# A change to a kernel

A Trainium2 kernel in Tile. Each change is traced through the code before it is run; then its result is given, and at the end why.

## The inputs

From the reference program:

~~~python
kernel_name = 'mk_adaln_ffn_d2_seqx_r8_82e8f0'
~~~

The reference program's inputs, by name, type and shape:

~~~text
x: float32 [8, 128, 512]
itok_B_0_7: int32 [8]
itok_B_3_7: int32 [8]
L0_cond_W: float32 [512, 512]
L0_cond_Wr: float32 [8, 512]
L0_cond_A: float32 [8, 16, 512]
L0_cond_B: float32 [8, 512, 16]
L0_ffn_qweight_gu: uint32 [64, 2752]
L0_ffn_qzeros_gu: uint32 [4, 344]
L0_ffn_scales_gu: float32 [4, 2752]
L0_ffn_g_idx_gu: int32 [512]
L0_ffn_qweight_down: uint32 [172, 512]
L0_ffn_qzeros_down: uint32 [10, 64]
L0_ffn_scales_down: float32 [10, 512]
L0_ffn_g_idx_down: int32 [1376]
L1_cond_weight: float32 [8, 512, 512]
L1_ffn_ln_w: float32 [512]
L1_ffn_gate_w: float32 [1792, 512]
L1_ffn_up_w: float32 [1792, 512]
L1_ffn_down_w: float32 [512, 1792]
~~~

## The kernel

This version passes the check below.

~~~python
from contextlib import ExitStack
import numpy as np
import concourse.bacc as bacc
import concourse.bass as bass
import concourse.tile as tile
from concourse import mybir
from concourse._compat import with_exitstack
from concourse.bass_utils import run_bass_kernel_spmd
from concourse.masks import make_identity
F32 = mybir.dt.float32
F32R = mybir.dt.float32r
I32 = mybir.dt.int32
U32 = mybir.dt.uint32
AF = mybir.ActivationFunctionType
ALU = mybir.AluOpType
P = 128
B, T, D = 8, 128, 512
NT = B * T
TB = 512
NTB = NT // TB
KC = D // P
E, R = 8, 16
LANG_BIAS = 5.0
SCALING = 2.0
RMS_EPS = 1e-5
INTER0 = 1376
NW = INTER0 // 8
NREM = NW - P
NREMF = 8 * NREM
NJ0 = 11
CH0 = [P] * 10 + [NREMF - 2 * P]
GROUPS0 = [(0, 4), (4, 8), (8, 11)]
NG_GU = 4
NG_D = 10
INTER1 = 1792
NJ1 = INTER1 // P
BLOCKS1 = [(0, 4), (4, 8), (8, 11), (11, 14)]
EPS = 2.0**-12
HSCALE = 1.0 - 2.0**-13
def rem_pieces(jj, width):
    at = 0
    while at < width:
        s, r = divmod(P * jj + at, NREM)
        n = min(NREM - r, width - at)
        yield s, r, r + n, at
        at += n
@with_exitstack
def adaln_ffn_kernel(ctx: ExitStack, tc: tile.TileContext, a, out):
    nc = tc.nc
    const = ctx.enter_context(tc.tile_pool(name="const", bufs=1, side="left"))
    work = ctx.enter_context(tc.tile_pool(name="work", bufs=3, side="left"))
    psum = ctx.enter_context(tc.tile_pool(name="psum", bufs=8, space=bass.MemoryType.PSUM))
    def bank(name):
        return psum.tile([P, 512], F32, tag="ps", name=name)
    xT = const.tile([P, KC, NT], F32, name="xT")
    aT = const.tile([P, KC, NT], F32, name="aT")
    gu_stack, wd_stack, cond_stack = ExitStack(), ExitStack(), ExitStack()
    gup = gu_stack.enter_context(tc.tile_pool(name="gup", bufs=1, side="left"))
    wdp = wd_stack.enter_context(tc.tile_pool(name="wdp", bufs=1, side="right"))
    cp = cond_stack.enter_context(tc.tile_pool(name="cond", bufs=1, side="right"))
    def split(x, hld, scaled=False):
        hi, lo, di = hld
        nc.scalar.activation(hi, x, AF.Copy, scale=HSCALE)
        low = x if scaled else lo.bitcast(F32)
        nc.gpsimd.tensor_tensor(x if scaled else lo, x, hi.bitcast(F32), ALU.subtract)
        if scaled:
            nc.scalar.activation(lo, x, AF.Copy, scale=1.0 / EPS)
        nc.vector.scalar_tensor_tensor(di, low, -1.0 / EPS, hi.bitcast(F32), ALU.mult, ALU.add)
    def products(banks, pairs):
        b0, b1 = banks
        n = len(pairs)
        for i, (w, r) in enumerate(pairs):
            nc.tensor.matmul(b0, lhsT=w[0], rhs=r[0], start=(i == 0), stop=False)
        for i, (w, r) in enumerate(pairs):
            nc.tensor.matmul(b1, lhsT=w[2], rhs=r[2], start=(i == 0), stop=(i == n - 1))
        for i, (w, r) in enumerate(pairs):
            nc.tensor.matmul(b0, lhsT=w[1], rhs=r[1], start=False, stop=(i == n - 1))
    def joined(out, banks, tmp, add=None):
        nc.scalar.activation(tmp, banks[1], AF.Copy, scale=-EPS)
        if add is not None:
            nc.gpsimd.tensor_tensor(tmp, tmp, add, ALU.add)
        nc.vector.scalar_tensor_tensor(out, banks[0], 1.0 + EPS, tmp, ALU.mult, ALU.add)
    g_idx = const.tile([P, KC + NJ0], I32, name="g_idx")
    nc.sync.dma_start(out=g_idx[:, :KC], in_=a["g_idx_gu"])
    nc.sync.dma_start(out=g_idx[:, KC:], in_=a["g_idx_d"])
    ids = const.tile([P, 2, B], I32, name="ids")
    nc.sync.dma_start(out=ids[:, 0, :], in_=a["ids0"].partition_broadcast(P))
    nc.sync.dma_start(out=ids[:, 1, :], in_=a["ids1"].partition_broadcast(P))
    wrT = cp.tile([P, KC, E], F32, name="wrT")
    nc.sync.dma_start(out=wrT, in_=a["WrT"])
    xsrc = a["xT"].rearrange("(c p) t -> p c t", p=P)
    aTw = cp.tile([P, KC, E * R], F32, name="aTw")
    wT = cp.tile([P, KC, D], F32, name="wT")
    bT = cp.tile([P, D], F32, name="bT")
    for c in range(KC):
        (nc.sync, nc.scalar)[c % 2].dma_start(out=xT[:, c, :], in_=xsrc[:, c, :])
    nc.scalar.dma_start(out=aTw, in_=a["AT"])
    nc.scalar.dma_start(out=wT, in_=a["WT"])
    nc.scalar.dma_start(out=bT, in_=a["BT"])
    qw = gup.tile([P, 2 * INTER0], U32, name="qw")
    nc.sync.dma_start(out=qw[0:64, :], in_=a["qw_gu"])
    nc.scalar.dma_start(out=qw[64:128, :], in_=a["qw_gu"])
    qwd = wdp.tile([P, D], U32, name="qwd")
    nc.sync.dma_start(out=qwd, in_=a["qw_d"][0:P, :])
    qwdr = wdp.tile([P, 3, D], U32, name="qwdr")
    nc.sync.dma_start(
        out=qwdr[:, 0:2, :], in_=a["qw_d_rem"][0 : 2 * P, :].rearrange("(j p) o -> p j o", p=P)
    )
    nc.sync.dma_start(out=qwdr[: CH0[10], 2, :], in_=a["qw_d_rem"][2 * P :, :])
    shr = wdp.tile([P, 3], U32, name="shr")
    nc.sync.dma_start(out=shr, in_=a["rem_shifts"])
    ln_w = const.tile([P, KC], F32, name="ln_w")
    nc.sync.dma_start(out=ln_w, in_=a["ln_w"])
    iota_p = const.tile([P, 1], I32, name="iota_p")
    nc.gpsimd.iota(iota_p, pattern=[[0, 1]], base=0, channel_multiplier=1)
    iota_e = const.tile([P, E], I32, name="iota_e")
    nc.gpsimd.iota(iota_e, pattern=[[1, E]], base=0, channel_multiplier=0)
    ident = const.tile([P, P], F32, name="ident")
    make_identity(nc, ident)
    eps = const.tile([P, 1], F32, name="eps")
    nc.gpsimd.memset(eps, RMS_EPS)
    def in_range(dst, src, n, name):
        wrap = const.tile(list(src.shape), F32, name=f"wrap_{name}")
        nc.vector.tensor_scalar(wrap, src, 0.0, float(n), ALU.is_lt, ALU.mult)
        nc.vector.tensor_tensor(wrap, wrap, src, ALU.add)
        nc.vector.tensor_scalar(dst, wrap, 0.0, float(n - 1), ALU.max, ALU.min)
    idx = const.tile([P, KC + NJ0], I32, name="idx")
    in_range(idx[:, :KC], g_idx[:, :KC], NG_GU, "gu")
    in_range(idx[:, KC:], g_idx[:, KC:], NG_D, "d")
    lora = const.tile([P, B], F32, name="lora")
    in_range(lora, ids[:, 1, :], E, "l1")
    row1 = const.tile([P, B], I32, name="row1")
    nc.vector.scalar_tensor_tensor(
        row1, lora, float(P), iota_p.to_broadcast([P, B]), ALU.mult, ALU.add
    )
    def gather(dst, table, at, n=P):
        nc.gpsimd.indirect_dma_start(
            out=dst,
            out_offset=None,
            in_=table,
            in_offset=bass.IndirectOffsetOnAxis(ap=at[:n, :], axis=0),
        )
    sg, qz = {}, gup.tile([P, KC, 2 * NW], U32, name="qz")
    def gather_scales(g):
        j0, j1 = GROUPS0[g]
        n = 2 * sum(CH0[j0:j1])
        sg[g] = gup.tile([P, KC, 1024], F32, tag="sg", bufs=2, name=f"sg{g}")
        for c in range(KC):
            gather(sg[g][:, c, :n], a[f"sc_gu{g}"], idx[:, c : c + 1])
    for c in range(KC):
        gather(qz[:, c, :], a["qz_gu"], idx[:, c : c + 1])
    gather_scales(0)
    gather_scales(1)
    wd = wdp.tile([P, NJ0, D], F32, name="wd")
    qzd = wdp.tile([P, NJ0, D // 8], U32, name="qzd")
    for k in range(NJ0):
        gather(qzd[: CH0[k], k, :], a["qz_d"], idx[:, KC + k : KC + k + 1], CH0[k])
        gather(wd[: CH0[k], k, :], a["sc_d"], idx[:, KC + k : KC + k + 1], CH0[k])
    pl = bank("logits")
    for b in range(B):
        for c in range(KC):
            nc.tensor.matmul(
                pl[:, b * E : (b + 1) * E],
                lhsT=xT[:, c, b * T : (b + 1) * T],
                rhs=wrT[:, c, :],
                start=(c == 0),
                stop=(c == KC - 1),
            )
    ebc = iota_e[:, None, :].to_broadcast([P, B, E])
    logits = cp.tile([P, B, E], F32, name="logits_sb")
    nc.vector.tensor_tensor(
        logits, ids[:, 0, :, None].to_broadcast([P, B, E]), ebc, ALU.is_equal
    )
    nc.vector.scalar_tensor_tensor(
        logits.rearrange("p b e -> p (b e)"),
        logits.rearrange("p b e -> p (b e)"),
        LANG_BIAS,
        pl[:, : B * E],
        ALU.mult,
        ALU.add,
    )
    top = cp.tile([P, B, 8], F32, name="top")
    topi = cp.tile([P, B, 8], U32, name="topi")
    for b in range(B):
        nc.vector.max(top[:, b, :], logits[:, b, :])
        nc.vector.max_index(topi[:, b, :], top[:, b, :], logits[:, b, :])
    w = cp.tile([P, 2, B, 1], F32, name="w")
    dif = cp.tile([P, B, 1], F32, name="dif")
    ex = cp.tile([P, B, 1], F32, name="ex")
    nc.vector.tensor_tensor(dif, top[:, :, 1:2], top[:, :, 0:1], ALU.subtract)
    nc.scalar.activation(ex, dif, AF.Exp)
    nc.vector.tensor_scalar(dif, ex, 1.0, None, ALU.add)
    nc.vector.reciprocal(dif, dif)
    nc.vector.tensor_scalar(w[:, 0], dif, SCALING, None, ALU.mult)
    nc.vector.tensor_tensor(w[:, 1], w[:, 0], ex, ALU.mult)
    gates = cp.tile([P, B, E], F32, name="gates")
    second = cp.tile([P, B, E], F32, name="second")
    for n, g in enumerate((gates, second)):
        nc.vector.tensor_tensor(g, topi[:, :, n : n + 1].to_broadcast([P, B, E]), ebc, ALU.is_equal)
        nc.vector.tensor_tensor(g, g, w[:, n].to_broadcast([P, B, E]), ALU.mult)
    nc.vector.tensor_tensor(gates, gates, second, ALU.add)
    gx = cp.tile([P, B * E, R], F32, name="gx")
    nc.vector.tensor_copy(
        gx, gates.rearrange("p b e -> p (b e)")[:, :, None].to_broadcast([P, B * E, R])
    )
    for tb in range(NTB):
        cols = slice(tb * TB, (tb + 1) * TB)
        ph = bank("h")
        for c in range(KC):
            nc.tensor.matmul(
                ph, lhsT=aTw[:, c, :], rhs=xT[:, c, cols], start=(c == 0), stop=(c == KC - 1)
            )
        base = []
        for m in range(KC):
            pb = bank("base")
            base.append(pb)
            for c in range(KC):
                nc.tensor.matmul(
                    pb, lhsT=wT[:, c, m * P : (m + 1) * P], rhs=xT[:, c, cols], start=(c == 0), stop=False
                )
        pg = bank("gT")
        for i in range(TB // T):
            b = tb * (TB // T) + i
            nc.tensor.transpose(
                pg[:, i * T : (i + 1) * T],
                gx[:, b * E : (b + 1) * E, :].rearrange("p e r -> p (e r)"),
                ident,
            )
        gT = cp.tile([P, TB], F32, tag="gT", bufs=2, name="gT_sb")
        nc.scalar.copy(gT, pg)
        hg = cp.tile([P, TB], F32, tag="hg", bufs=2, name="hg")
        nc.vector.tensor_tensor(hg, gT, ph, ALU.mult)
        for m in range(KC):
            nc.tensor.matmul(
                base[m], lhsT=bT[:, m * P : (m + 1) * P], rhs=hg, start=False, stop=True
            )
            nc.scalar.copy(aT[:, m, cols], base[m])
    cond_stack.close()
    nc.vector.tensor_scalar(qw[64:128, :], qw[64:128, :], 4, None, ALU.logical_shift_right)
    def nibble(dst, src, s):
        nc.vector.tensor_scalar(dst, src, 4 * s, 15, ALU.logical_shift_right, ALU.bitwise_and)
    def gate_up_weights(j):
        n = CH0[j]
        at = 2 * P * j
        wq = gup.tile([P, KC, 2 * n], U32, tag="wq", bufs=2, name="wq")
        zq = gup.tile([P, KC, 2 * n], U32, tag="zq", bufs=2, name="zq")
        wf = gup.tile([P, KC, 2 * n], F32, tag="wf", bufs=3, name="wf")
        for c in range(KC):
            nibble(wq[:, c, :], qw[:, at : at + 2 * n], 2 * c)
        if j < 8:
            nibble(zq, qz[:, :, : 2 * P], j)
        else:
            zv = zq.rearrange("p c (h n) -> p c h n", h=2)
            rem = qz[:, :, 2 * P :].rearrange("p c (h r) -> p c h r", h=2)
            for s, r0, r1, col in rem_pieces(j - 8, n):
                nibble(zv[:, :, :, col : col + r1 - r0], rem[:, :, :, r0:r1], s)
        nc.vector.scalar_tensor_tensor(wf, wq, 1.0, zq, ALU.subtract, ALU.subtract)
        g = next(i for i, (j0, j1) in enumerate(GROUPS0) if j0 <= j < j1)
        off = 2 * P * (j - GROUPS0[g][0])
        nc.vector.tensor_tensor(wf, wf, sg[g][:, :, off : off + 2 * n], ALU.mult)
        return wf
    def down_weights(k0, k1):
        n = CH0[k0]
        nk = k1 - k0
        wq = gup.tile([P, nk, D], U32, tag="wq", bufs=2, name="wqd")
        zq = gup.tile([P, nk, D], U32, tag="zq", bufs=2, name="zqd")
        t = gup.tile([P, nk, D], F32, tag="td", name="td")
        for k in range(k0, k1):
            if k < 8:
                nibble(wq[:, k - k0, :], qwd, k)
            else:
                nc.vector.tensor_tensor(
                    wq[:n, k - k0, :],
                    qwdr[:n, k - 8, :],
                    shr[:n, k - 8 : k - 7].to_broadcast([n, D]),
                    ALU.logical_shift_right,
                )
        if k0 >= 8:
            nc.vector.tensor_scalar(wq[:n], wq[:n], 15, None, ALU.bitwise_and)
        zv = zq.rearrange("p k (o s) -> p k o s", s=8)
        for s in range(8):
            nibble(zv[:n, :, :, s], qzd[:n, k0:k1, :], s)
        nc.vector.scalar_tensor_tensor(t[:n], wq[:n], 1.0, zq[:n], ALU.subtract, ALU.subtract)
        nc.vector.tensor_tensor(wd[:n, k0:k1, :], t[:n], wd[:n, k0:k1, :], ALU.mult)
    hp = wd_stack.enter_context(tc.tile_pool(name="h0", bufs=1, side="right"))
    h0 = hp.tile([P, NJ0, NT], F32, name="h0")
    def gate_up(wt, n, rhs, dst):
        for tb in range(NTB):
            cols = slice(tb * TB, (tb + 1) * TB)
            pg, pu = bank("gate"), bank("up")
            for half, ps in enumerate((pg, pu)):
                for c in range(KC):
                    nc.tensor.matmul(
                        ps[:n, :],
                        lhsT=wt[:, c, half * n : (half + 1) * n],
                        rhs=rhs[:, c, cols],
                        start=(c == 0),
                        stop=(c == KC - 1),
                    )
            s = work.tile([P, TB], F32, tag="t0", bufs=2, name="silu")
            nc.scalar.activation(s[:n, :], pg[:n, :], AF.Silu)
            nc.vector.tensor_tensor(dst[:n, cols], s[:n, :], pu[:n, :], ALU.mult)
    AHEAD = 2
    ready = {j: gate_up_weights(j) for j in range(AHEAD)}
    down_blocks = [(0, 2), (2, 4), (4, 6), (6, 8), (8, 10), (10, 11)]
    for j in range(NJ0):
        if j + AHEAD < NJ0:
            if j + AHEAD == GROUPS0[1][0]:
                gather_scales(2)
            ready[j + AHEAD] = gate_up_weights(j + AHEAD)
        gate_up(ready.pop(j), CH0[j], aT, h0[:, j, :])
        if 3 <= j < 3 + len(down_blocks):
            down_weights(*down_blocks[j - 3])
    gu_stack.close()
    l1 = ctx.enter_context(tc.tile_pool(name="l1", bufs=1, side="left"))
    ad_stack = ExitStack()
    ad = ad_stack.enter_context(tc.tile_pool(name="ad", bufs=1, side="left"))
    w1s, wgus = {}, {}
    def load_w1(b):
        w1s[b] = ad.tile([P, KC * D], F32, tag="w1", bufs=3, name="w1")
        gather(w1s[b], a["w1"], row1[:, b : b + 1])
    def load_wgu(j):
        wgus[j] = l1.tile([P, KC, 2 * P], F32, tag="wgu", bufs=2, name="wgu")
        nc.sync.dma_start(out=wgus[j], in_=a["wgu1"][j])
    for b in range(3):
        load_w1(b)
    nx3 = [l1.tile([P, KC, NT], F32R, name=f"nx{i}") for i in range(3)]
    for j in range(2):
        load_wgu(j)
    for tb in range(NTB):
        cols = slice(tb * TB, (tb + 1) * TB)
        for m in range(KC):
            ps = bank("down0")
            for k in range(NJ0):
                nc.tensor.matmul(
                    ps,
                    lhsT=wd[: CH0[k], k, m * P : (m + 1) * P],
                    rhs=h0[: CH0[k], k, cols],
                    start=(k == 0),
                    stop=(k == NJ0 - 1),
                )
            nc.vector.tensor_tensor(xT[:, m, cols], xT[:, m, cols], ps, ALU.add)
    wd_stack.close()
    f1 = ctx.enter_context(tc.tile_pool(name="f1", bufs=1, side="right"))
    def adapt(b):
        ps = bank("adapt")
        wt = w1s.pop(b)
        for c in range(KC):
            nc.tensor.matmul(
                ps,
                lhsT=xT[:, c, b * T : (b + 1) * T],
                rhs=wt[:, c * D : (c + 1) * D],
                start=(c == 0),
                stop=(c == KC - 1),
            )
        sq = ad.tile([P, D], F32, tag="sq", bufs=2, name="sq")
        ss = ad.tile([P, 1], F32, tag="ss", bufs=3, name="ss")
        nc.scalar.activation(sq, ps, AF.Square, accum_out=ss)
        nc.scalar.activation(ss, ss, AF.Sqrt, bias=eps, scale=1.0 / D)
        nc.vector.reciprocal(ss, ss)
        nx = ad.tile([P, D], F32, tag="nx", bufs=2, name="nx")
        nc.vector.tensor_scalar(nx, ps, ss, None, ALU.mult)
        return nx
    def normed(b, nx):
        pt = bank("nxT")
        for c in range(KC):
            nc.tensor.transpose(pt[:, c * T : (c + 1) * T], nx[:, c * P : (c + 1) * P], ident)
        nc.vector.tensor_tensor(
            aT[:, :, b * T : (b + 1) * T],
            pt.rearrange("p (c t) -> p c t", c=KC),
            ln_w[:, :, None].to_broadcast([P, KC, T]),
            ALU.mult,
        )
        at = slice(b * T, (b + 1) * T)
        split(aT[:, :, at], [x[:, :, at] for x in nx3], scaled=True)
    prev = None
    for b in range(B):
        nx = adapt(b)
        if b + 3 < B:
            load_w1(b + 3)
        if prev is not None:
            normed(b - 1, prev)
        prev = nx
    normed(B - 1, prev)
    ad_stack.close()
    fh = ctx.enter_context(tc.tile_pool(name="fh", bufs=1, side="left"))
    w3, d3, h3 = {}, {}, {}
    def prepare(j):
        w3[j] = [f1.tile([P, KC, 2 * P], F32R, tag=f"w{i}", bufs=2, name=f"w{i}") for i in range(3)]
        split(wgus.pop(j), w3[j])
        if j + 2 < NJ1:
            load_wgu(j + 2)
    def prepare_down(j):
        raw = f1.tile([P, D], F32, tag="wd", bufs=2, name="wd1")
        nc.sync.dma_start(out=raw, in_=a["wd1"][:, j, :])
        d3[j] = [f1.tile([P, D], F32R, tag=f"d{i}", bufs=4, name=f"d{i}") for i in range(3)]
        split(raw, d3[j], scaled=True)
    def gate_up3(j, tb):
        cols = slice(tb * TB, (tb + 1) * TB)
        banks = [(bank(f"{n}"), bank(f"{n}d")) for n in ("gate", "up")]
        got = []
        for half in range(2):
            products(
                banks[half],
                [
                    ([w[:, c, half * P : (half + 1) * P] for w in w3[j]], [x[:, c, cols] for x in nx3])
                    for c in range(KC)
                ],
            )
            t = work.tile([P, TB], F32, tag=f"t{half}", bufs=2, name=f"t{half}")
            joined(t, banks[half], t)
            got.append(t)
        nc.scalar.activation(got[0], got[0], AF.Silu)
        nc.vector.tensor_tensor(got[1], got[0], got[1], ALU.mult)
        h3[j, tb] = [fh.tile([P, TB], F32R, tag=f"h{i}", bufs=9, name=f"h{i}") for i in range(3)]
        split(got[1], h3[j, tb])
    prepare(0)
    prepare(1)
    for j0, j1 in BLOCKS1:
        for j in range(j0, j1):
            prepare_down(j)
            for tb in range(NTB):
                gate_up3(j, tb)
            if j + 2 < NJ1:
                prepare(j + 2)
        for tb in range(NTB):
            cols = slice(tb * TB, (tb + 1) * TB)
            for m in range(KC):
                banks = bank("down1"), bank("down1d")
                products(
                    banks,
                    [([w[:, m * P : (m + 1) * P] for w in d3[j]], h3[j, tb]) for j in range(j0, j1)],
                )
                tmp = work.tile([P, TB], F32, tag="t0", bufs=2, name="dt")
                if j1 < NJ1:
                    joined(xT[:, m, cols], banks, tmp, add=xT[:, m, cols])
                else:
                    joined(tmp, banks, tmp, add=xT[:, m, cols])
                    nc.sync.dma_start(out=out[m * P : (m + 1) * P, cols], in_=tmp)
def hidden_order(w, axis):
    w = np.moveaxis(np.asarray(w), axis, 0)
    rest = w.shape[1:]
    w = w.reshape(64, 4, 2, *rest)
    w = np.moveaxis(w, 0, 2).reshape(D, *rest)
    return np.moveaxis(w, 0, axis)
def inner_order(w, axis):
    w = np.moveaxis(np.asarray(w), axis, 0)
    rest = w.shape[1:]
    w = np.moveaxis(w.reshape(NW, 8, *rest), 1, 0)
    main = w[:, :P].reshape(8 * P, *rest)
    rem = w[:, P:].reshape(NREMF, *rest)
    return np.moveaxis(np.concatenate([main, rem]), 0, axis)
def gate_up_order(w):
    n = w.shape[0]
    gate, up = (inner_order(h, 1) for h in (w[:, :INTER0], w[:, INTER0:]))
    cols = []
    for j, width in enumerate(CH0):
        cols += [gate[:, P * j : P * j + width], up[:, P * j : P * j + width]]
    return np.concatenate(cols, axis=1).reshape(n, 2 * INTER0)
def chunks(w):
    return w.reshape(-1, P, w.shape[1]).transpose(1, 0, 2)
def laid_out(i):
    sc = gate_up_order(i["L0_ffn_scales_gu"])
    qz = i["L0_ffn_qzeros_gu"].reshape(NG_GU, 2, NW)
    g_d = np.concatenate([inner_order(i["L0_ffn_g_idx_down"], 0), np.zeros(P - CH0[10], np.int32)])
    rem = np.minimum(np.arange(3 * P), NREMF - 1)
    gate, up = (i[k].reshape(NJ1, P, KC, P).transpose(0, 3, 2, 1) for k in ("L1_ffn_gate_w", "L1_ffn_up_w"))
    d = {
        "xT": i["x"].reshape(NT, D).T,
        "ids0": i["itok_B_0_7"],
        "ids1": i["itok_B_3_7"],
        "WT": chunks(hidden_order(i["L0_cond_W"], 0).T),
        "WrT": chunks(i["L0_cond_Wr"].T),
        "AT": chunks(i["L0_cond_A"].reshape(E * R, D).T),
        "BT": hidden_order(i["L0_cond_B"], 1).transpose(0, 2, 1).reshape(E * R, D),
        "qw_gu": gate_up_order(i["L0_ffn_qweight_gu"]),
        "qz_gu": np.concatenate([qz[:, :, :P].reshape(NG_GU, -1), qz[:, :, P:].reshape(NG_GU, -1)], axis=1),
        "g_idx_gu": hidden_order(i["L0_ffn_g_idx_gu"], 0).reshape(KC, P).T,
        "qw_d": i["L0_ffn_qweight_down"],
        "qw_d_rem": np.tile(i["L0_ffn_qweight_down"][P:], (8, 1)),
        "rem_shifts": (4 * (rem // NREM)).astype(np.uint32).reshape(3, P).T,
        "qz_d": i["L0_ffn_qzeros_down"],
        "sc_d": i["L0_ffn_scales_down"],
        "g_idx_d": g_d.reshape(NJ0, P).T,
        "w1": i["L1_cond_weight"].transpose(0, 2, 1).reshape(E, KC, P, D).transpose(0, 2, 1, 3).reshape(E * P, KC * D),
        "ln_w": i["L1_ffn_ln_w"].reshape(KC, P).T,
        "wgu1": np.stack([gate, up], axis=3).reshape(NJ1, P, KC, 2 * P),
        "wd1": chunks(i["L1_ffn_down_w"].T),
    }
    for g, (j0, j1) in enumerate(GROUPS0):
        d[f"sc_gu{g}"] = sc[:, 2 * P * j0 : 2 * P * j0 + 2 * sum(CH0[j0:j1])]
    return {k: np.ascontiguousarray(v) for k, v in d.items()}
def kernel(**inputs):
    laid = laid_out({k: np.asarray(v) for k, v in inputs.items()})
    nc = bacc.Bacc("TRN2", target_bir_lowering=False, num_devices=1)
    arrays, aps = {}, {}
    for name, v in laid.items():
        arrays[f"in_{name}"] = v
        aps[name] = nc.dram_tensor(
            f"in_{name}", v.shape, mybir.dt.from_np(v.dtype), kind="ExternalInput"
        ).ap()
    out = nc.dram_tensor("out_0", (D, NT), F32, kind="ExternalOutput").ap()
    with tile.TileContext(nc) as tc:
        adaln_ffn_kernel(tc, aps, out)
    r = run_bass_kernel_spmd(nc, [arrays], core_ids=[0])
    got = np.asarray(r.results[0]["out_0"])
    return np.ascontiguousarray(got.reshape(D, B, T).transpose(1, 2, 0))
~~~

## The check

Each version is built for the chip and then run in the instruction-level simulator with its race detector on. The run must end, and the outputs must be finite and agree with the reference within bounds. A version can fail by a data race, a semaphore race, a deadlock, NaN or inf, wrong values, a read of memory that it has not written, or a refusal by the build. The simulator fills memory that was never written with NaN and refuses most reads of bytes that still belong to an earlier tile. Tile gives a tile its slot at its first write; tiles of one tag take their slots in the order in which the code first writes them, while other ready work may be reordered; a deadlock over slots is found when the kernel is built.

## Change 1, to the kernel above

~~~diff
--- before.py
+++ after.py
@@ -11,6 +11,8 @@
 F32R = mybir.dt.float32r
 I32 = mybir.dt.int32
 U32 = mybir.dt.uint32
+U16 = mybir.dt.uint16
+BF16 = mybir.dt.bfloat16
 AF = mybir.ActivationFunctionType
 ALU = mybir.AluOpType
 P = 128
@@ -29,7 +31,7 @@
 NREMF = 8 * NREM
 NJ0 = 11
 CH0 = [P] * 10 + [NREMF - 2 * P]
-GROUPS0 = [(0, 4), (4, 8), (8, 11)]
+GROUPS0 = [(0, 2), (2, 4), (4, 6), (6, 8), (8, 10), (10, 11)]
 NG_GU = 4
 NG_D = 10
 INTER1 = 1792
@@ -53,28 +55,31 @@
     def bank(name):
         return psum.tile([P, 512], F32, tag="ps", name=name)
     xT = const.tile([P, KC, NT], F32, name="xT")
-    aT = const.tile([P, KC, NT], F32, name="aT")
+    a3 = [const.tile([P, KC, NT], F32R, name=f"a{i}") for i in range(3)]
     gu_stack, wd_stack, cond_stack = ExitStack(), ExitStack(), ExitStack()
     gup = gu_stack.enter_context(tc.tile_pool(name="gup", bufs=1, side="left"))
     wdp = wd_stack.enter_context(tc.tile_pool(name="wdp", bufs=1, side="right"))
     cp = cond_stack.enter_context(tc.tile_pool(name="cond", bufs=1, side="right"))
-    def split(x, hld, scaled=False):
+    def split(x, hld, scaled=False, low_on=None):
         hi, lo, di = hld
         nc.scalar.activation(hi, x, AF.Copy, scale=HSCALE)
-        low = x if scaled else lo.bitcast(F32)
-        nc.gpsimd.tensor_tensor(x if scaled else lo, x, hi.bitcast(F32), ALU.subtract)
+        low = x if scaled else lo
+        (low_on or nc.vector).tensor_tensor(low, x, hi.bitcast(F32), ALU.subtract)
         if scaled:
             nc.scalar.activation(lo, x, AF.Copy, scale=1.0 / EPS)
+        else:
+            low = lo.bitcast(F32)
         nc.vector.scalar_tensor_tensor(di, low, -1.0 / EPS, hi.bitcast(F32), ALU.mult, ALU.add)
     def products(banks, pairs):
         b0, b1 = banks
         n = len(pairs)
         for i, (w, r) in enumerate(pairs):
-            nc.tensor.matmul(b0, lhsT=w[0], rhs=r[0], start=(i == 0), stop=False)
-        for i, (w, r) in enumerate(pairs):
             nc.tensor.matmul(b1, lhsT=w[2], rhs=r[2], start=(i == 0), stop=(i == n - 1))
-        for i, (w, r) in enumerate(pairs):
-            nc.tensor.matmul(b0, lhsT=w[1], rhs=r[1], start=False, stop=(i == n - 1))
+        for h in range(2):
+            for i, (w, r) in enumerate(pairs):
+                nc.tensor.matmul(
+                    b0, lhsT=w[h], rhs=r[h], start=(h == 0 and i == 0), stop=(h == 1 and i == n - 1)
+                )
     def joined(out, banks, tmp, add=None):
         nc.scalar.activation(tmp, banks[1], AF.Copy, scale=-EPS)
         if add is not None:
@@ -97,17 +102,26 @@
     nc.scalar.dma_start(out=aTw, in_=a["AT"])
     nc.scalar.dma_start(out=wT, in_=a["WT"])
     nc.scalar.dma_start(out=bT, in_=a["BT"])
-    qw = gup.tile([P, 2 * INTER0], U32, name="qw")
-    nc.sync.dma_start(out=qw[0:64, :], in_=a["qw_gu"])
-    nc.scalar.dma_start(out=qw[64:128, :], in_=a["qw_gu"])
-    qwd = wdp.tile([P, D], U32, name="qwd")
-    nc.sync.dma_start(out=qwd, in_=a["qw_d"][0:P, :])
-    qwdr = wdp.tile([P, 3, D], U32, name="qwdr")
+    qws = {}
+    def load_qw(g):
+        j0, j1 = GROUPS0[g]
+        n = 2 * sum(CH0[j0:j1])
+        qws[g] = gup.tile([P, 2, 4 * P], U16, tag="qw", bufs=2, name="qw")
+        for half in range(2):
+            nc.sync.dma_start(
+                out=qws[g][64 * half : 64 * half + 64, :, :n],
+                in_=a["qw_gu"][:, :, 2 * P * j0 : 2 * P * j0 + n],
+            )
+    load_qw(0)
+    load_qw(1)
+    qwd = gup.tile([P, 2, D], U16, name="qwd")
+    nc.sync.dma_start(out=qwd, in_=a["qw_d"])
+    qwdr = gup.tile([P, 3, D], U16, name="qwdr")
     nc.sync.dma_start(
         out=qwdr[:, 0:2, :], in_=a["qw_d_rem"][0 : 2 * P, :].rearrange("(j p) o -> p j o", p=P)
     )
     nc.sync.dma_start(out=qwdr[: CH0[10], 2, :], in_=a["qw_d_rem"][2 * P :, :])
-    shr = wdp.tile([P, 3], U32, name="shr")
+    shr = gup.tile([P, 3], U16, name="shr")
     nc.sync.dma_start(out=shr, in_=a["rem_shifts"])
     ln_w = const.tile([P, KC], F32, name="ln_w")
     nc.sync.dma_start(out=ln_w, in_=a["ln_w"])
@@ -140,19 +154,19 @@
             in_=table,
             in_offset=bass.IndirectOffsetOnAxis(ap=at[:n, :], axis=0),
         )
-    sg, qz = {}, gup.tile([P, KC, 2 * NW], U32, name="qz")
+    sg, qz = {}, gup.tile([P, KC, 2, 2 * NW], U16, name="qz")
     def gather_scales(g):
         j0, j1 = GROUPS0[g]
         n = 2 * sum(CH0[j0:j1])
-        sg[g] = gup.tile([P, KC, 1024], F32, tag="sg", bufs=2, name=f"sg{g}")
+        sg[g] = gup.tile([P, KC, 4 * P], F32, tag="sg", bufs=2, name="sg")
         for c in range(KC):
             gather(sg[g][:, c, :n], a[f"sc_gu{g}"], idx[:, c : c + 1])
     for c in range(KC):
-        gather(qz[:, c, :], a["qz_gu"], idx[:, c : c + 1])
+        gather(qz[:, c].rearrange("p h n -> p (h n)"), a["qz_gu"], idx[:, c : c + 1])
     gather_scales(0)
     gather_scales(1)
     wd = wdp.tile([P, NJ0, D], F32, name="wd")
-    qzd = wdp.tile([P, NJ0, D // 8], U32, name="qzd")
+    qzd = gup.tile([P, NJ0, P], U16, name="qzd")
     for k in range(NJ0):
         gather(qzd[: CH0[k], k, :], a["qz_d"], idx[:, KC + k : KC + k + 1], CH0[k])
         gather(wd[: CH0[k], k, :], a["sc_d"], idx[:, KC + k : KC + k + 1], CH0[k])
@@ -234,40 +248,61 @@
             nc.tensor.matmul(
                 base[m], lhsT=bT[:, m * P : (m + 1) * P], rhs=hg, start=False, stop=True
             )
-            nc.scalar.copy(aT[:, m, cols], base[m])
+            hi, lo, di = (x[:, m, cols] for x in a3)
+            low = work.tile([P, TB], F32, tag="t0", bufs=2, name="low")
+            nc.scalar.activation(hi, base[m], AF.Copy, scale=HSCALE)
+            nc.vector.tensor_tensor(low, base[m], hi.bitcast(F32), ALU.subtract)
+            nc.scalar.activation(lo, low, AF.Copy, scale=1.0 / EPS)
+            nc.vector.scalar_tensor_tensor(di, low, -1.0 / EPS, hi.bitcast(F32), ALU.mult, ALU.add)
     cond_stack.close()
-    nc.vector.tensor_scalar(qw[64:128, :], qw[64:128, :], 4, None, ALU.logical_shift_right)
     def nibble(dst, src, s):
         nc.vector.tensor_scalar(dst, src, 4 * s, 15, ALU.logical_shift_right, ALU.bitwise_and)
+    def quant(shape):
+        return [
+            gup.tile(shape, dt, tag=name, bufs=1, name=name)
+            for name, dt in (("wq", U16), ("zq", U16), ("dq", BF16))
+        ]
+    w3 = {}
+    def split_weights(pool, bufs, raw, j, n, low_on=None):
+        w3[j] = []
+        for half in range(2):
+            t = [pool.tile([P, KC, P], F32R, tag=f"w{i}", bufs=bufs, name=f"w{i}") for i in range(3)]
+            t = [x[:, :, :n] for x in t]
+            split(raw[:, :, half * n : (half + 1) * n], t, low_on=low_on)
+            w3[j].append(t)
     def gate_up_weights(j):
         n = CH0[j]
-        at = 2 * P * j
-        wq = gup.tile([P, KC, 2 * n], U32, tag="wq", bufs=2, name="wq")
-        zq = gup.tile([P, KC, 2 * n], U32, tag="zq", bufs=2, name="zq")
-        wf = gup.tile([P, KC, 2 * n], F32, tag="wf", bufs=3, name="wf")
-        for c in range(KC):
-            nibble(wq[:, c, :], qw[:, at : at + 2 * n], 2 * c)
+        g = next(i for i, (j0, j1) in enumerate(GROUPS0) if j0 <= j < j1)
+        off = 2 * P * (j - GROUPS0[g][0])
+        if off == 0:
+            odd = qws[g][64:128, :, : 2 * sum(CH0[slice(*GROUPS0[g])])]
+            nc.vector.tensor_scalar(odd, odd, 4, None, ALU.logical_shift_right)
+        wq, zq, dq = quant([P, KC, 2 * n])
+        for odd in range(2):
+            nibble(wq[:, odd::2, :], qws[g][:, :, off : off + 2 * n], 2 * odd)
         if j < 8:
-            nibble(zq, qz[:, :, : 2 * P], j)
+            nibble(zq, qz[:, :, j // 4, : 2 * P], j % 4)
         else:
             zv = zq.rearrange("p c (h n) -> p c h n", h=2)
-            rem = qz[:, :, 2 * P :].rearrange("p c (h r) -> p c h r", h=2)
             for s, r0, r1, col in rem_pieces(j - 8, n):
-                nibble(zv[:, :, :, col : col + r1 - r0], rem[:, :, :, r0:r1], s)
-        nc.vector.scalar_tensor_tensor(wf, wq, 1.0, zq, ALU.subtract, ALU.subtract)
-        g = next(i for i, (j0, j1) in enumerate(GROUPS0) if j0 <= j < j1)
-        off = 2 * P * (j - GROUPS0[g][0])
-        nc.vector.tensor_tensor(wf, wf, sg[g][:, :, off : off + 2 * n], ALU.mult)
-        return wf
+                rem = qz[:, :, s // 4, 2 * P :].rearrange("p c (h r) -> p c h r", h=2)
+                nibble(zv[:, :, :, col : col + r1 - r0], rem[:, :, :, r0:r1], s % 4)
+        nc.vector.tensor_tensor(dq, wq, zq, ALU.subtract)
+        wf = gup.tile([P, KC, 2 * n], F32, tag="wf", bufs=1, name="wf")
+        nc.vector.scalar_tensor_tensor(
+            wf, dq, 1.0, sg[g][:, :, off : off + 2 * n], ALU.subtract, ALU.mult
+        )
+        split_weights(gup, 3, wf, j, n)
+        if j + 1 == GROUPS0[g][1] and g + 2 < len(GROUPS0):
+            load_qw(g + 2)
+            gather_scales(g + 2)
     def down_weights(k0, k1):
         n = CH0[k0]
         nk = k1 - k0
-        wq = gup.tile([P, nk, D], U32, tag="wq", bufs=2, name="wqd")
-        zq = gup.tile([P, nk, D], U32, tag="zq", bufs=2, name="zqd")
-        t = gup.tile([P, nk, D], F32, tag="td", name="td")
+        wq, zq, dq = quant([P, nk, D])
         for k in range(k0, k1):
             if k < 8:
-                nibble(wq[:, k - k0, :], qwd, k)
+                nibble(wq[:, k - k0, :], qwd[:, k // 4, :], k % 4)
             else:
                 nc.vector.tensor_tensor(
                     wq[:n, k - k0, :],
@@ -277,38 +312,39 @@
                 )
         if k0 >= 8:
             nc.vector.tensor_scalar(wq[:n], wq[:n], 15, None, ALU.bitwise_and)
-        zv = zq.rearrange("p k (o s) -> p k o s", s=8)
-        for s in range(8):
-            nibble(zv[:n, :, :, s], qzd[:n, k0:k1, :], s)
-        nc.vector.scalar_tensor_tensor(t[:n], wq[:n], 1.0, zq[:n], ALU.subtract, ALU.subtract)
-        nc.vector.tensor_tensor(wd[:n, k0:k1, :], t[:n], wd[:n, k0:k1, :], ALU.mult)
+        for r in range(4):
+            nibble(zq[:n, :, r * P : (r + 1) * P], qzd[:n, k0:k1, :], r)
+        nc.vector.tensor_tensor(dq[:n], wq[:n], zq[:n], ALU.subtract)
+        nc.vector.scalar_tensor_tensor(
+            wd[:n, k0:k1, :], dq[:n], 1.0, wd[:n, k0:k1, :], ALU.subtract, ALU.mult
+        )
     hp = wd_stack.enter_context(tc.tile_pool(name="h0", bufs=1, side="right"))
     h0 = hp.tile([P, NJ0, NT], F32, name="h0")
-    def gate_up(wt, n, rhs, dst):
-        for tb in range(NTB):
-            cols = slice(tb * TB, (tb + 1) * TB)
-            pg, pu = bank("gate"), bank("up")
-            for half, ps in enumerate((pg, pu)):
-                for c in range(KC):
-                    nc.tensor.matmul(
-                        ps[:n, :],
-                        lhsT=wt[:, c, half * n : (half + 1) * n],
-                        rhs=rhs[:, c, cols],
-                        start=(c == 0),
-                        stop=(c == KC - 1),
-                    )
-            s = work.tile([P, TB], F32, tag="t0", bufs=2, name="silu")
-            nc.scalar.activation(s[:n, :], pg[:n, :], AF.Silu)
-            nc.vector.tensor_tensor(dst[:n, cols], s[:n, :], pu[:n, :], ALU.mult)
-    AHEAD = 2
-    ready = {j: gate_up_weights(j) for j in range(AHEAD)}
+    def gate_up(j, tb, n, out):
+        cols = slice(tb * TB, (tb + 1) * TB)
+        got = []
+        for half, name in enumerate(("gate", "up")):
+            banks = bank(name), bank(f"{name}d")
+            w = w3[j][half]
+            products(
+                [x[:n] for x in banks], [([x[:, c] for x in w], [x[:, c, cols] for x in a3]) for c in range(KC)]
+            )
+            t = work.tile([P, TB], F32, tag=f"t{half}", bufs=2, name=f"t{half}")[:n]
+            joined(t, [x[:n] for x in banks], t)
+            got.append(t)
+        nc.scalar.activation(got[0], got[0], AF.Silu)
+        out = got[1] if out is None else out
+        nc.vector.tensor_tensor(out, got[0], got[1], ALU.mult)
+        return out
+    AHEAD = 1
+    for j in range(AHEAD):
+        gate_up_weights(j)
     down_blocks = [(0, 2), (2, 4), (4, 6), (6, 8), (8, 10), (10, 11)]
     for j in range(NJ0):
         if j + AHEAD < NJ0:
-            if j + AHEAD == GROUPS0[1][0]:
-                gather_scales(2)
-            ready[j + AHEAD] = gate_up_weights(j + AHEAD)
-        gate_up(ready.pop(j), CH0[j], aT, h0[:, j, :])
+            gate_up_weights(j + AHEAD)
+        for tb in range(NTB):
+            gate_up(j, tb, CH0[j], h0[: CH0[j], j, tb * TB : (tb + 1) * TB])
         if 3 <= j < 3 + len(down_blocks):
             down_weights(*down_blocks[j - 3])
     gu_stack.close()
@@ -324,9 +360,14 @@
         nc.sync.dma_start(out=wgus[j], in_=a["wgu1"][j])
     for b in range(3):
         load_w1(b)
-    nx3 = [l1.tile([P, KC, NT], F32R, name=f"nx{i}") for i in range(3)]
     for j in range(2):
         load_wgu(j)
+    def prepare(j):
+        split_weights(l1, 4, wgus.pop(j), j, P, nc.gpsimd)
+        if j + 2 < NJ1:
+            load_wgu(j + 2)
+    prepare(0)
+    prepare(1)
     for tb in range(NTB):
         cols = slice(tb * TB, (tb + 1) * TB)
         for m in range(KC):
@@ -353,26 +394,26 @@
                 start=(c == 0),
                 stop=(c == KC - 1),
             )
-        sq = ad.tile([P, D], F32, tag="sq", bufs=2, name="sq")
+        sq = work.tile([P, D], F32, tag="t0", bufs=2, name="sq")
         ss = ad.tile([P, 1], F32, tag="ss", bufs=3, name="ss")
         nc.scalar.activation(sq, ps, AF.Square, accum_out=ss)
         nc.scalar.activation(ss, ss, AF.Sqrt, bias=eps, scale=1.0 / D)
         nc.vector.reciprocal(ss, ss)
-        nx = ad.tile([P, D], F32, tag="nx", bufs=2, name="nx")
+        nx = work.tile([P, D], F32, tag="t1", bufs=2, name="nx")
         nc.vector.tensor_scalar(nx, ps, ss, None, ALU.mult)
         return nx
     def normed(b, nx):
         pt = bank("nxT")
         for c in range(KC):
             nc.tensor.transpose(pt[:, c * T : (c + 1) * T], nx[:, c * P : (c + 1) * P], ident)
+        raw = ad.tile([P, KC, T], F32, tag="raw", bufs=2, name="raw")
         nc.vector.tensor_tensor(
-            aT[:, :, b * T : (b + 1) * T],
+            raw,
             pt.rearrange("p (c t) -> p c t", c=KC),
             ln_w[:, :, None].to_broadcast([P, KC, T]),
             ALU.mult,
         )
-        at = slice(b * T, (b + 1) * T)
-        split(aT[:, :, at], [x[:, :, at] for x in nx3], scaled=True)
+        split(raw, [x[:, :, b * T : (b + 1) * T] for x in a3], scaled=True)
     prev = None
     for b in range(B):
         nx = adapt(b)
@@ -384,38 +425,16 @@
     normed(B - 1, prev)
     ad_stack.close()
     fh = ctx.enter_context(tc.tile_pool(name="fh", bufs=1, side="left"))
-    w3, d3, h3 = {}, {}, {}
-    def prepare(j):
-        w3[j] = [f1.tile([P, KC, 2 * P], F32R, tag=f"w{i}", bufs=2, name=f"w{i}") for i in range(3)]
-        split(wgus.pop(j), w3[j])
-        if j + 2 < NJ1:
-            load_wgu(j + 2)
+    d3, h3 = {}, {}
     def prepare_down(j):
         raw = f1.tile([P, D], F32, tag="wd", bufs=2, name="wd1")
         nc.sync.dma_start(out=raw, in_=a["wd1"][:, j, :])
         d3[j] = [f1.tile([P, D], F32R, tag=f"d{i}", bufs=4, name=f"d{i}") for i in range(3)]
-        split(raw, d3[j], scaled=True)
+        split(raw, d3[j], scaled=True, low_on=nc.gpsimd)
     def gate_up3(j, tb):
-        cols = slice(tb * TB, (tb + 1) * TB)
-        banks = [(bank(f"{n}"), bank(f"{n}d")) for n in ("gate", "up")]
-        got = []
-        for half in range(2):
-            products(
-                banks[half],
-                [
-                    ([w[:, c, half * P : (half + 1) * P] for w in w3[j]], [x[:, c, cols] for x in nx3])
-                    for c in range(KC)
-                ],
-            )
-            t = work.tile([P, TB], F32, tag=f"t{half}", bufs=2, name=f"t{half}")
-            joined(t, banks[half], t)
-            got.append(t)
-        nc.scalar.activation(got[0], got[0], AF.Silu)
-        nc.vector.tensor_tensor(got[1], got[0], got[1], ALU.mult)
+        h = gate_up(j, tb, P, None)
         h3[j, tb] = [fh.tile([P, TB], F32R, tag=f"h{i}", bufs=9, name=f"h{i}") for i in range(3)]
-        split(got[1], h3[j, tb])
-    prepare(0)
-    prepare(1)
+        split(h, h3[j, tb])
     for j0, j1 in BLOCKS1:
         for j in range(j0, j1):
             prepare_down(j)
@@ -443,6 +462,16 @@
     w = w.reshape(64, 4, 2, *rest)
     w = np.moveaxis(w, 0, 2).reshape(D, *rest)
     return np.moveaxis(w, 0, axis)
+def x_order(w, axis):
+    w = np.moveaxis(np.asarray(w), axis, 0)
+    rest = w.shape[1:]
+    w = np.moveaxis(w.reshape(64, 2, 4, *rest), (2, 1), (0, 1)).reshape(D, *rest)
+    return np.moveaxis(w, 0, axis)
+def x_order_undone(w):
+    return np.moveaxis(w.reshape(4, 2, 64, -1), (0, 1), (2, 1)).reshape(D, -1)
+def pairs(w):
+    w = np.ascontiguousarray(w).astype("<u4").view("<u2")
+    return w.reshape(w.shape[0], -1, 2).transpose(0, 2, 1)
 def inner_order(w, axis):
     w = np.moveaxis(np.asarray(w), axis, 0)
     rest = w.shape[1:]
@@ -463,29 +492,32 @@
     sc = gate_up_order(i["L0_ffn_scales_gu"])
     qz = i["L0_ffn_qzeros_gu"].reshape(NG_GU, 2, NW)
     g_d = np.concatenate([inner_order(i["L0_ffn_g_idx_down"], 0), np.zeros(P - CH0[10], np.int32)])
-    rem = np.minimum(np.arange(3 * P), NREMF - 1)
+    nib = np.minimum(np.arange(3 * P), NREMF - 1) // NREM
+    qd = pairs(x_order(i["L0_ffn_qweight_down"], 1))
     gate, up = (i[k].reshape(NJ1, P, KC, P).transpose(0, 3, 2, 1) for k in ("L1_ffn_gate_w", "L1_ffn_up_w"))
     d = {
-        "xT": i["x"].reshape(NT, D).T,
+        "xT": x_order(i["x"].reshape(NT, D), 1).T,
         "ids0": i["itok_B_0_7"],
         "ids1": i["itok_B_3_7"],
-        "WT": chunks(hidden_order(i["L0_cond_W"], 0).T),
-        "WrT": chunks(i["L0_cond_Wr"].T),
-        "AT": chunks(i["L0_cond_A"].reshape(E * R, D).T),
+        "WT": chunks(x_order(hidden_order(i["L0_cond_W"], 0), 1).T),
+        "WrT": chunks(x_order(i["L0_cond_Wr"], 1).T),
+        "AT": chunks(x_order(i["L0_cond_A"].reshape(E * R, D), 1).T),
         "BT": hidden_order(i["L0_cond_B"], 1).transpose(0, 2, 1).reshape(E * R, D),
-        "qw_gu": gate_up_order(i["L0_ffn_qweight_gu"]),
-        "qz_gu": np.concatenate([qz[:, :, :P].reshape(NG_GU, -1), qz[:, :, P:].reshape(NG_GU, -1)], axis=1),
+        "qw_gu": pairs(gate_up_order(i["L0_ffn_qweight_gu"])),
+        "qz_gu": pairs(
+            np.concatenate([qz[:, :, :P].reshape(NG_GU, -1), qz[:, :, P:].reshape(NG_GU, -1)], axis=1)
+        ).reshape(NG_GU, -1),
         "g_idx_gu": hidden_order(i["L0_ffn_g_idx_gu"], 0).reshape(KC, P).T,
-        "qw_d": i["L0_ffn_qweight_down"],
-        "qw_d_rem": np.tile(i["L0_ffn_qweight_down"][P:], (8, 1)),
-        "rem_shifts": (4 * (rem // NREM)).astype(np.uint32).reshape(3, P).T,
-        "qz_d": i["L0_ffn_qzeros_down"],
-        "sc_d": i["L0_ffn_scales_down"],
+        "qw_d": qd[:P],
+        "qw_d_rem": np.concatenate([qd[P:, s // 4] for s in range(8)]),
+        "rem_shifts": (4 * (nib % 4)).astype(np.uint16).reshape(3, P).T,
+        "qz_d": pairs(i["L0_ffn_qzeros_down"]).reshape(NG_D, P),
+        "sc_d": x_order(i["L0_ffn_scales_down"], 1),
         "g_idx_d": g_d.reshape(NJ0, P).T,
-        "w1": i["L1_cond_weight"].transpose(0, 2, 1).reshape(E, KC, P, D).transpose(0, 2, 1, 3).reshape(E * P, KC * D),
+        "w1": x_order(i["L1_cond_weight"], 2).transpose(0, 2, 1).reshape(E, KC, P, D).transpose(0, 2, 1, 3).reshape(E * P, KC * D),
         "ln_w": i["L1_ffn_ln_w"].reshape(KC, P).T,
         "wgu1": np.stack([gate, up], axis=3).reshape(NJ1, P, KC, 2 * P),
-        "wd1": chunks(i["L1_ffn_down_w"].T),
+        "wd1": chunks(x_order(i["L1_ffn_down_w"], 0).T),
     }
     for g, (j0, j1) in enumerate(GROUPS0):
         d[f"sc_gu{g}"] = sc[:, 2 * P * j0 : 2 * P * j0 + 2 * sum(CH0[j0:j1])]
@@ -504,4 +536,4 @@
         adaln_ffn_kernel(tc, aps, out)
     r = run_bass_kernel_spmd(nc, [arrays], core_ids=[0])
     got = np.asarray(r.results[0]["out_0"])
-    return np.ascontiguousarray(got.reshape(D, B, T).transpose(1, 2, 0))
+    return np.ascontiguousarray(x_order_undone(got).reshape(D, B, T).transpose(1, 2, 0))
~~~

### Trace

1. Hunks in order.
- `U16`, `BF16` added; `GROUPS0` becomes six groups.
- `aT` (F32) gives way to three F32R tiles `a3`. `split` moves its subtract to VectorE by default; `products` issues `b1` first.
- `qw` becomes tag "qw", bufs 2, U16, loaded per group; `qwd`, `qwdr`, `shr`, `qzd` move to `gup` as U16; `sg` shrinks to `4 * P` columns.
- The cond epilogue splits `base[m]` into `a3` through "t0".
- `quant` tags wq, zq, dq (bufs 1), `wf` bufs 1, `split_weights` with tags w0..w2 (bufs 3 in `gup`, 4 in `l1`).
- `down_weights` uses halves; `gate_up` is shared; `AHEAD = 1`.
- `prepare(0)`, `prepare(1)` move ahead of down0; `sq`, `nx` move to "t0", "t1"; `raw` is new.
- Host: `x_order`, `pairs`, `x_order_undone`.

2. SBUF per partition, in KiB. The Trainium skill, SBUF — State Buffer, gives about 208 usable. `const`: xT 16, a3 48, small tiles about 1: 65. `work`: t0 4, t1 4: 8. `gup`: qw 4, qwd 2, qwdr 3, qz 2.7, sg 16, qzd 2.75, wq/zq/dq 6, wf 4, w0..w2 3×3×2 = 18: 58.5. `wd` 22.
- Cond phase: `cp` is wT 8, aTw 2, bT 2, gx 4, gT 4, hg 4, small 2: 26. Total about 180.
- Gate-up phase: `h0` 44 replaces `cp`: 197.5.
- Down0: 73 + l1 (wgu 8, w 3×4×2 = 24) + ad (w1 24, raw 4) + 66 = 199.
- Layer 1: 73 + 32 + fh 54 + f1 28 = 187.
The closest phase keeps about 9 KiB.

3. Slots of w0..w2 in `gup`, bufs 3, two tiles per j. Can a cycle form? j=0 takes slots A, B. `gate_up_weights(1)` half 0 takes C; half 1 needs A, released after the gate matmuls of `gate_up(0, 0)` and `gate_up(0, 1)`, which come later in the code. With the up matmuls, those need four "ps" banks per tb, eight in all, so both tb are issued without evacuation. Their evacuation uses t0, t1, whose earlier holders (`low`) do not depend on j=1. Trip j=5: half 0 of j=6 takes the slot of j=4's last half and half 1 waits for j=5 half 0. `down_weights` needs wq, zq, dq only; `dq` of j+1 is released once `wf` is written, and `wf` waits on the split of j half 1, which waits on `gate_up(j-1)`. `gate_up(j, tb, ...)` depends on neither the waiting write of half 1 nor those tags' later tiles, and other ready work may be reordered, so no cycle is forced. Tile's order within "ps" has only earlier banks ahead.

4. Tags qw and sg. `load_qw(g + 2)` and `gather_scales(g + 2)` come after the last reads of group g (j=1 loads g=2, j=7 loads g=5; at j=9, g=4, `g + 2 < 6` is false). Group 5 has n = 2×96 = 192; load, shift and `nibble` all stop at 192. The shift on rows 64:128 runs once per group through `off == 0`.

5. `l1` w tags, bufs 4: `prepare(0)`, `prepare(1)` fill four slots; `prepare(j + 2)` follows both `gate_up3(j, tb)`, which free j's two. `wgu`: `load_wgu(2)` follows the split of `wgus[0]`. "t1": `nx(b)` and `nx(b-1)` are both live, two slots; `nx(b+1)` follows `normed(b-1)`. `h` in layer 1 is `got[1]`, released by its split. All close.

6. Writes before reads. `a3` is fully written by the cond loop (tb 0..1, m 0..3), then rewritten by `normed` for b 0..7; these are tracked tile accesses. At j=10 the weights `[:, :, :96]` are written and read as such; banks and `t` use `[:96]`; `h0[:96, 10]` is read as `h0[: CH0[k], k]`. `down_weights(10, 11)` keeps `[:n]` throughout.

7. Accumulation flags. `b1` starts at i=0 and stops at the last; `b0` starts at h=0,i=0 and stops at h=1,i=last. They are separate banks. Non-scaled weights: hi·hi' + lo·(lo'/EPS) times (1+EPS), minus EPS(hi − lo/EPS)(hi' − lo'/EPS), leaves hi·hi' + hi·lo' + lo·hi' + lo·lo'/EPS·EPS, the full product. The cond epilogue produces the scaled form, matching. ScalarE and VectorE both read `base[m]`, but the subtract reads `hi` and so follows the ScalarE read; it has one PSUM input.

8. Gate-up indices. Word row r = p mod 64 holds rows 8r+nibble; chunk c wants nibble 2c + (p≥64). `wq[:, odd::2]` gives c = odd + 2h from half h, shift 8·odd: nibble 4h + 2·odd = 2c. The pre-shift by 4 adds one; for odd=1 the total is 12 bits, inside 16. Zeros: nibble j is half `j // 4`, position `j % 4`; the gathered row is 2×344 elements, equal to the table row. `dq` lies in −15..15, exact in BF16; (dq − 1)·scale equals the old form.

9. Down indices. `x_order`: new position 128r + 64h + w holds original 8w + 4h + r. `qzd` column 64h + w, nibble r is the zero of original column 8w + 4h + r, written to `zq[..., r*P + 64h + w]`: agreement. `qd` has shape (172, 2, 512); remainder row s·44 + r comes from half `s // 4` with shift 4·(s mod 4). `xT`, the contraction axes of WT, WrT, AT, w1 and the output axes of qw_d, sc_d, wd1 share the order. `x_order_undone` moves (r,h,w) to (w,h,r), the inverse.

10. Operand legality. New: shifts and masks on U16 in and out; the Trainium skill, DVE: scalar operands, raw-bit mode, write accounting and state across instructions, states that a uint16 stream is zero-extended on read and its low 16 bits written back, so these are exact. `tensor_tensor(dq, wq, zq)` converts integers to fp32. All DMAs and gathers keep equal dtypes on both sides, so the sync queue casts nothing. Two-input VectorE ops start at partition 0 on both inputs. GpSimd subtracts touch SBUF only. VectorE now writes F32R `lo`; it already writes F32R `di`, and every F32R matmul operand is written under its F32R name. The F32R matmul with 96 stationary columns is new; the Trainium skill, PSUM — Partial Sum Buffer, reports float32r matmuls forcing all column groups and a 70-column case clearing only written quadrants, so 96 columns cover three whole quadrants, and only those are read. Any further builder check on this shape or on a U16 shift by tensor is not among the printed lines.

11. Weighing. No certain fault appears in space, slots, indices or values. The riskiest new access is the half-1 write of w0..w2 with `bufs=3`, issued in the code ahead of the matmuls that free its slot; it closes because `gate_up(j, tb, ...)` depends on neither that write nor those tags' later tiles. Next come the 96-column F32R matmul and U16 operands at build. The forecast is a pass.

Verdict before the run: it passes the check (chance of passing: 66 in 100).

### Result

The version passed the check. It also gave the right result on a Trainium2 chip.

## Why change 1 passed

A near version read memory that it had not written, or went out of bounds:

~~~text
RuntimeError: Attempt to read data for sbuf tensor qw_1122 (id: 178) accessed memory that's potentially conflicting with
  - qw_683 (line 109, id: 109)
~~~

From that version to this one:

~~~diff
--- before.py
+++ after.py
@@ -276,7 +276,6 @@
         off = 2 * P * (j - GROUPS0[g][0])
         if off == 0:
-            nc.vector.tensor_scalar(
-                qws[g][64:128], qws[g][64:128], 4, None, ALU.logical_shift_right
-            )
+            odd = qws[g][64:128, :, : 2 * sum(CH0[slice(*GROUPS0[g])])]
+            nc.vector.tensor_scalar(odd, odd, 4, None, ALU.logical_shift_right)
         wq, zq, dq = quant([P, KC, 2 * n])
         for odd in range(2):
~~~

The most fragile place is the last tile of tag "qw". Each tile is `[P, 2, 4 * P]`, 512 columns, and `load_qw` fills only `:n` with `n = 2 * sum(CH0[j0:j1])`. Groups 0 to 4 give 512. Group `(10, 11)` gives 2 × 96 = 192, because `CH0[10]` = 8 × 44 − 256. With `bufs=2`, columns 192 to 511 of that slot still hold an earlier group's words.

The deciding rule is the simulator's, and the message shows a case of it: most reads of bytes that still belong to an earlier tile are refused. The line that keeps the kernel right is `odd = qws[g][64:128, :, : 2 * sum(CH0[slice(*GROUPS0[g])])]`, which bounds the shift to the loaded columns.

The near version shifted all of `qws[g][64:128]`, and the read of qw_1122 conflicted with qw_683. qw_1122 is likely group 5's tile, the only one partly loaded, and qw_683 likely an earlier holder of its slot. The kernel before the change also shifted a whole half, `qw[64:128, :]`, but its DMA had filled all `2 * INTER0` columns.

`nibble` reads only `off : off + 2 * n`, so the stale columns of the near version would likely not reach a weight on a chip (not run).

The trace in hindsight. Step 4 decided it: "load, shift and `nibble` all stop at 192". Step 11 ranked the w0..w2 slots as riskiest, while the near version broke at the shift.

Step 2 is false at "qz 2.7": `qz` is 4 × 2 × 344 × 2 = 5504 bytes, 5.4 KiB. So `gup` is 61.1, not "58.5"; cond is about 182, not "about 180"; gate-up is about 200, not "197.5". Gate-up is then the closest phase, with about 8 KiB left, not "about 9".

Step 10 left builder checks on the 96-column F32R matmul and the U16 tensor shift open. The build accepted both, and the chip run gave the right result.

To carry over. When a tile of a shared tag is sized for the largest group and the last group loads fewer columns, check that every read of it, in-place shifts included, stops at the loaded width.
